# A change to a kernel

A Trainium2 kernel in raw Bass. Each change is traced through the code before it is run; then its result is given, and at the end why.

## The inputs

The reference program's inputs, by name, type and shape:

~~~text
x: float32 [64, 64, 256]
cond_256: float32 [64, 64]
L0_cond_norm_w: float32 [256, 64]
L0_cond_up_w: float32 [2048, 256]
L0_cond_down_w: float32 [256, 1024]
L1_cond_attn_gamma_w: float32 [256, 64]
L1_cond_attn_beta_w: float32 [256, 64]
L1_cond_W_q: float32 [256, 256]
L1_cond_W_k: float32 [256, 256]
L1_cond_W_v: float32 [256, 256]
L1_cond_W_o: float32 [256, 256]
L1_cond_attn_alpha_w: float32 [256, 64]
L1_cond_ffn_gamma_w: float32 [256, 64]
L1_cond_ffn_beta_w: float32 [256, 64]
L1_cond_gate_w: float32 [1024, 256]
L1_cond_hidden_w: float32 [1024, 256]
L1_cond_out_w: float32 [256, 1024]
L1_cond_out_b: float32 [256]
L1_cond_ffn_alpha_w: float32 [256, 64]
L2_cond_Wd: float32 [128, 256]
L2_cond_bd: float32 [128]
L2_cond_Wu: float32 [256, 128]
L2_cond_bu: float32 [256]
L2_cond_Wdd: float32 [32768, 64]
L2_cond_bdd: float32 [32768]
L2_cond_Wdu: float32 [32768, 64]
L2_cond_bdu: float32 [32768]
L3_cond_weight: float32 [256]
L3_cond_bias: float32 [256]
L3_cond_lin_w: float32 [256, 64]
L3_cond_lin_b: float32 [256]
~~~

## The kernel

This version passes the check below. Parts that the changes do not touch are left out, as marked.

~~~python
from contextlib import ExitStack
import concourse.bass as bass
from concourse import mybir
FP32 = mybir.dt.float32
FP32R = mybir.dt.float32r
BF16 = mybir.dt.bfloat16
ALU = mybir.AluOpType
ACT = mybir.ActivationFunctionType
AX = mybir.AxisListType
P = 128
B, L, D, C = 64, 64, 256, 64
T = B * L
DH = D // P
FF = 1024
FC = FF // P
# ... lines 16 to 20 left out
NORM, GAMMA1, BETA1, ALPHA1, GAMMA2, BETA2, ALPHA2, TAR = range(8)
NV = 8
# ... lines 23 to 33 left out
class Step:
    def __init__(self, t, k, n, turns=0):
        self.t, self.k, self.n, self.turns = t, k, n, turns
    def live(self, lag):
        return not isinstance(self.t, int) or 0 <= self.t - lag < self.n
    def first(self):
        return isinstance(self.t, int) and self.t == 0
    def last(self, lag):
        return isinstance(self.t, int) and self.t - lag == self.n - 1
    def first_tile(self, lag):
        return isinstance(self.t, int) and self.t == lag
    def at(self, lag):
        return self.t - lag if lag else self.t
    def turn(self, lag, ring):
        return (self.t - lag - self.slot(lag, ring)) // ring + 1
    def slot(self, lag, ring):
        return (self.k - lag) % ring
# ... lines 51 to 61 left out
def wait(eng, sem, count):
    if not isinstance(count, int) or count > 0:
        eng.wait_ge(sem, count)
def hold(eng, passed):
    eng.sem_inc(passed, 1)
def program(nc, io, out):
    with ExitStack() as ctx:
        def sb(name, shape, dt=FP32, c=ctx):
            return c.enter_context(nc.sbuf_tensor(name, shape, dt))
        wide = [ctx.enter_context(nc.psum_tensor(f"banks{i}", [P, 1024], FP32)) for i in range(4)]
        bank = [wide[i // 2][:, i % 2 * 512:i % 2 * 512 + 512] for i in range(8)]
        core = dict(
            x=sb("x_sb", [P, DH, T]),
            stat=sb("stat", [P, T]),
            cond=sb("cond_vectors", [P, NV, DH, B]),
            ones=sb("ones", [P, P]),
            ident=sb("ident", [P, P]),
            vecs=sb("vecs", [P, 16]),
# ... lines 80 to 88 left out
        core["mlp_sems"] = {n: ctx.enter_context(nc.semaphore("m_" + n)) for n in "xn_done h_done h_hi_done h_ready".split()}
        core["att_in"] = core["mlp_in"][:].rearrange("p h t -> p (h t)")[:, 0:DH * GT1].rearrange("p (h t) -> p h t", h=DH)
        core["att_parts"] = [[parts[0][:, :, 0:GT1]] for parts in core["mlp_parts"]]
        core["att_sems"] = {n: ctx.enter_context(nc.semaphore("att_" + n)) for n in
# ... lines 93 to 99 left out
        adapter_w = nc.dram_tensor("adapter_w", [B, P * GEN_N], FP32, kind="Internal").ap()
        base_w = nc.dram_tensor("base_w", [2, P // 2 * GEN_N], FP32, kind="Internal").ap()
        slot_loaded = [ctx.enter_context(nc.semaphore(f"slot_loaded{i}")) for i in range(T // GT3)]
# ... lines 103 to 112 left out
V_OUTB, V_BD, V_BU, V_LNW, V_LNB, V_LINB, V_EVEN, V_ODD = 0, 2, 3, 5, 7, 9, 11, 12
def attention_input(nc, pool, core, s, part):
    x, cond, stat, h, S = core["x"], core["cond"], core["stat"], core["att_in"], core["att_sems"]
# ... lines 116 to 120 left out
    if part == 0:
        pool.wait_ge(core["stat_loaded"], 16 * s.turn(0, 2))
        wait(pool, S["h_ready"], t)
        nc.gpsimd.tensor_tensor(h[:], x[:, :, bass.ds(t * GT1, GT1)], stat[:, bass.ds(t * GT1, GT1)].unsqueeze(1).to_broadcast([P, DH, GT1]),
                                ALU.mult).then_inc(S["xn_done"], 1)
    elif part == 1:
        pool.wait_ge(S["xn_done"], 2 * t + 1)
        nc.gpsimd.tensor_tensor(hb, hb, of_batches(GAMMA1), ALU.mult).then_inc(S["xn_done"], 1)
        pool.wait_ge(S["xn_done"], 2 * t + 2)
        nc.gpsimd.tensor_tensor(hb, hb, of_batches(BETA1), ALU.add).then_inc(S["h_done"], 1)
# ... lines 131 to 134 left out
    S = core["att_sems"]
    act.wait_ge(S["h_done"], t + 1)
    nc.scalar.activation(core["att_parts"][0][k], core["att_in"][:], ACT.Copy).then_inc(S["h_hi_done"], 1)
def layer0(nc, io, core, bank, sb, sem, early):
# ... lines 139 to 143 left out
    x, cond, stat, vecs, wscale, rstd0 = (core[n] for n in ("x", "cond", "stat", "vecs", "wscale", "rstd0"))
# ... lines 145 to 175 left out
    def sync_program(sp):
# ... lines 177 to 182 left out
        def load_tokens(s):
            k = s.slot(0, 4)
            sp.dma_start(tokens[:, k, :], io["x_tok"][:, bass.ds(s.at(0) * D, D)]).then_inc(tokens_loaded[k], 16)
        def load_stage(s):
            sp.dma_start(stage[:, s.slot(0, 4), :], io["w1_t"][:, bass.ds(s.at(0) * WCH, WCH)]).then_inc(
# ... lines 188 to 196 left out
        def load_again(s):
            if s.live(3):
# ... lines 199 to 201 left out
                sp.dma_start(again[:, k, :], io["x_tok"][:, bass.ds(s.at(3) * D, D)]).then_inc(again_loaded[k], 16)
        def store_rows(s):
            if s.slot(0, 4) == 0 and s.live(12):
                sp.wait_ge(Z["lines_done"], s.turn(12, 4))
                hold(sp, Z["sp_passed"])
                sp.dma_start(rstd_row[bass.ds(s.at(12) * P, 4 * P)].rearrange("(t p) -> t p", p=P), lines[:]).then_inc(Z["row_stored"], 16)
        def spread_rows(s):
            if s.slot(0, 4) == 2 and s.live(14):
# ... lines 210 to 213 left out
                sp.dma_start(stat[:, bass.ds(s.at(14) * P, 4 * P)],
                             rstd_row[bass.ds(s.at(14) * P, 4 * P)].unsqueeze(0).to_broadcast([P, 4 * P])).then_inc(stat_loaded, 16)
# ... lines 216 to 237 left out
        sp.dma_start(vecs[:, 0:13], io["vecs"]).then_inc(Z["loaded_vecs"], 16)
# ... lines 239 to 257 left out
    def split_tile(pool, s):
# ... lines 259 to 268 left out
        nc.gpsimd.tensor_tensor(xs[:, k].rearrange("p h (b l) -> p h b l", b=BT),
                                x[:, :, bass.ds(t * P, P)].rearrange("p h (b l) -> p h b l", b=BT),
                                cond[:, NORM, :, bass.ds(t * BT, BT)].unsqueeze(3).to_broadcast([P, DH, BT, L]),
                                ALU.mult).then_inc(Z["xs_done"], 1)
# ... lines 273 to 277 left out
    def row_scale(pool, s, lag):
# ... lines 279 to 281 left out
        nc.gpsimd.tensor_tensor(ss[:, column], ss[:, column], wscale[:, 3:4], ALU.add).then_inc(Z["mean_done"], 1)
# ... lines 283 to 292 left out
    def row_scales(pool, s):
        if s.slot(0, 4) == 3 and s.live(7):
# ... lines 295 to 297 left out
            nc.gpsimd.tensor_tensor(row_squares[:, group], row_squares[:, group], wscale[:, 3:4].to_broadcast([P, 4]),
                                    ALU.add).then_inc(Z["row_mean_done"], 1)
# ... lines 300 to 358 left out
    def y_transposes(pe, s):
# ... lines 360 to 362 left out
        if s.live(3):
# ... lines 364 to 366 left out
            wait(pe, Z["x_done"], s.at(3))
# ... lines 368 to 402 left out
    def square_tokens(act, s, lag):
# ... lines 404 to 407 left out
        nc.scalar.activation(squared[:], tokens[:, k, :], ACT.Square, scale=D ** -0.5,
                             accum_out=ss[:, bass.ds(t, 1)]).then_inc(Z["squared_done"], 1)
    def square_rows(act, s):
        if s.live(3):
# ... lines 412 to 415 left out
            nc.scalar.activation(squared_rows[:], y[:], ACT.Square, scale=D ** -0.5,
                                 accum_out=row_squares[:, bass.ds(t, 1)]).then_inc(Z["rows_done"], 1)
# ... lines 418 to 424 left out
    def take_x(act, s):
        take_lines(act, s)
        if s.live(4):
            act.wait_ge(Z["yt_ready"], s.at(4) + 1)
            hold(act, Z["passed"])
            nc.scalar.activation(x[:, :, bass.ds(s.at(4) * P, P)], yt_ps, ACT.Copy).then_inc(Z["x_done"], 1)
    def scalar_program(act):
        def gate(s, j):
# ... lines 433 to 437 left out
            nc.scalar.activation(gelu[:, j, :], bank[2 * j + 1][:, :], ACT.Gelu,
                                 scale=rstd0[:, bass.ds(s.at(0), 1)]).then_inc(Z["gelu_done"], 1)
# ... lines 440 to 448 left out
        def body(s):
# ... lines 450 to 464 left out
            if s.first_tile(2):
                cond_vectors(BETA2, 2, late_ps, 2)
                act.wait_ge(Z["loaded_vecs"], 32)
                for m in range(DH):
                    nc.scalar.activation(cond[:, TAR, m, :], late_ps[:, (2 * DH + m) * B:(2 * DH + m + 1) * B], ACT.Tanh,
                                         bias=vecs[:, V_LINB + m:V_LINB + m + 1]).then_inc(Z["cond_done"], 1)
# ... lines 471 to 480 left out
    def add_tokens(ve, s):
        if s.live(3):
# ... lines 483 to 488 left out
            nc.vector.scalar_tensor_tensor(out=y[:], in0=y_ps, scalar=small[:, s.slot(3, 4), 3:4], in1=again[:, k, :],
                                           op0=ALU.mult, op1=ALU.add).then_inc(Z["y_done"], 1)
    def quantise(ve, s):
        if s.live(1):
            t, k = s.at(1), s.slot(1, 2)
            ve.wait_ge(Z["small_step"], 3 * t + 3)
            nc.vector.tensor_scalar(h[:, k], h[:, k], small[:, s.slot(1, 4), 2:3], ROUND, ALU.mult, ALU.add).then_inc(Z["round_done"], 1)
# ... lines 496 to 499 left out
    def y_scale(ve, s):
        if s.live(1):
            m = small[:, s.slot(1, 4), :]
            nc.vector.tensor_scalar(m[:, 3:4], m[:, 0:1], 1e-5, wscale[:, 0:1], ALU.max, ALU.mult).then_inc(Z["y_scale_done"], 1)
    def vector_program(ve):
        flat = downq[:].rearrange("p c d -> p (c d)")
        def prepare_down():
            ve.wait_ge(Z["down_total"], 1)
            nc.vector.tensor_scalar(wscale[:, 1:2], down_ps, 1.0 / (D * FF), 1e-5, ALU.mult, ALU.max).then_inc(Z["down_step"], 1)
            ve.wait_ge(Z["down_step"], 1)
            nc.vector.tensor_scalar(wscale[:, 2:3], wscale[:, 1:2], -0.5, None, ALU.mult).then_inc(Z["down_step"], 1)
            nc.vector.tensor_scalar(wscale[:, 4:5], wscale[:, 1:2], 0.5, None, ALU.mult).then_inc(Z["down_step"], 1)
            nc.vector.tensor_scalar(wscale[:, 0:1], wscale[:, 1:2], 1.0 / 127.0, None, ALU.mult).then_inc(Z["down_step"], 1)
# ... lines 513 to 519 left out
        def gated(s, j):
# ... lines 521 to 524 left out
            nc.vector.scalar_tensor_tensor(out=h[:, k, j * 512:(j + 1) * 512], in0=bank[2 * j][:, :], scalar=rstd0[:, bass.ds(t, 1)],
                                           in1=gelu[:, j, :], op0=ALU.mult, op1=ALU.mult).then_inc(Z["h_done"], 1)
        def largest(s):
# ... lines 528 to 532 left out
            nc.vector.tensor_scalar(m[:, 1:2], m[:, 0:1], 1e-5, 1.0 / 127.0, ALU.max, ALU.mult).then_inc(Z["small_step"], 1)
# ... lines 534 to 551 left out
        nc.vector.tensor_scalar(cond[:, NORM, :, :], norm_ps.rearrange("p (h b) -> p h b", h=DH), 1.0, None, ALU.add).then_inc(Z["norm_done"], 1)
# ... lines 553 to 557 left out
        pipeline(ve, N, 4, 4, body, stop=N)
    return dict(sems=Z, sync=sync_program, gpsimd=gpsimd_program, tensor=tensor_program, scalar=scalar_program, vector=vector_program,
                w1_low=w1_low, row_scales=row_scales, row_lines=row_lines, take_lines=take_lines, down=down, y_transposes=y_transposes,
                square_rows=square_rows, take_x=take_x, add_tokens=add_tokens, quantise=quantise, y_scale=y_scale)
def mlp_input(nc, pool, core, t, k, parts):
    x, cond, stat, h, S = core["x"], core["cond"], core["stat"], core["mlp_in"], core["mlp_sems"]
# ... lines 564 to 567 left out
    if 0 in parts:
        wait(pool, S["h_ready"], t)
        nc.gpsimd.tensor_tensor(h[:], x[:, :, bass.ds(t * GT3, GT3)], stat[:, bass.ds(t * GT3, GT3)].unsqueeze(1).to_broadcast([P, DH, GT3]),
                                ALU.mult).then_inc(S["xn_done"], 1)
    if 1 in parts:
        pool.wait_ge(S["xn_done"], 2 * t + 1)
        nc.gpsimd.tensor_tensor(hb, hb, of_batches(GAMMA2), ALU.mult).then_inc(S["xn_done"], 1)
    if 2 in parts:
        pool.wait_ge(S["xn_done"], 2 * t + 2)
        nc.gpsimd.tensor_tensor(hb, hb, of_batches(BETA2), ALU.add).then_inc(S["h_done"], 1)
# ... lines 578 to 581 left out
    S = core["mlp_sems"]
    act.wait_ge(S["h_done"], t + 1)
    nc.scalar.activation(core["mlp_parts"][0][k][:], core["mlp_in"][:], ACT.Copy).then_inc(S["h_hi_done"], 1)
def layers(nc, io, core, bank, keep, early, adapter_w, base_w, slot_loaded, out):
    GTA = GT1
# ... lines 587 to 591 left out
    GTS = GT3
    GBS = GTS // L
    NS = T // GTS
    LATE = 3
    x, cond, stat, vecs, wscale = core["x"], core["cond"], core["stat"], core["vecs"], core["wscale"]
    w1 = core["w1"]
    with ExitStack() as c:
# ... lines 599 to 602 left out
        with ExitStack() as cz:
            first = layer0(nc, io, core, bank, lambda name, shape, dt=FP32: sb(name, shape, dt, cz), sem, early)
        factors, scaled = core["gen_cond"]
        mx, rsum, rec = core["softmax"]
        with ExitStack() as ca:
            ks = sb("k_sb", [P, 2, 2, GBA, 2, L], within=ca)
# ... lines 609 to 618 left out
        for part, name in enumerate(("mlp_in_hi1", "mlp_in_lo1")):
            core["mlp_parts"][part].append(sb(name, [P, DH, GTS], FP32R))
        own = [sb(f"weight_slot{i}", [P, SLOT]) for i in range(2)]
        ya = sb("y_alpha2", [P, DH, GTS])
        silu, g = sb("silu", [P, 2, GTS]), sb("g", [P, 2, GTS])
        with ExitStack() as cg:
            gs = [sb("g_hi", [P, 2, GTS], FP32R, cg), sb("g_lo", [P, 2, GTS], FP32R, cg)]
        slots = weight_slots(core, own, gen_space)
        hyper, made = (ap[:].rearrange("p (k c n) -> p k c n", k=2, c=2) for ap in gen_space)
        base, delta_bias = ya[:, 0, :], ya[:, 1, :]
        ha, hs = core["att_parts"], core["mlp_parts"]
        wide = core["wide"]
        names = ("q_ready q_done k_ready k_done v_cleared v_ready v_low_done v_high_done "
                 "s_ready max_done sub_done exp_done sum_done rec_done norm_done pt_ready pt_done pv_ready ot_hi_done "
                 "ot_done o_ready ya_done x_done sq_done ss_ready ss_ln_done ss_done base_loaded base_done base_stored").split()
        A = {n: sem("a_" + n) for n in names} | core["att_sems"]
        names = ("gate_ready hidden_ready silu_done g_done g_hi_done g_ready g_used "
                 "ya_done x_done cond_loaded factors_ready gen_done gen_copied passed").split()
        S = {n: sem("m_" + n) for n in names} | core["mlp_sems"]
        hyper_loaded, base_copied, made_stored = ([sem(f"m_{n}{i}") for i in range(2)]
                                                  for n in ("hyper_loaded", "base_copied", "made_stored"))
        ending = adapter_and_norm(nc, core, bank, sb, sem, S, g, silu, ya, adapter_w, slots, slot_loaded, out)
        block = c.enter_context(nc.Block())
        Z, N0 = first["sems"], T // P
        e32, e33, e34, e35, e36, e37 = (Step(t, t % 4, N0) for t in range(N0, N0 + 6))
        a1, a2 = (Step(t, t % 2, NA) for t in (1, 2))
        d1, d2, d3, d4 = (Step(t, t % 2, NA) for t in range(NA + 1, NA + 5))
        s1 = Step(1, 1, NS)
        def batches(ap):
            return ap.rearrange("p h (b l) -> p h b l", b=GBA)
        def of_batches(v, t):
            return cond[:, v, :, bass.ds(t * GBA, GBA)].unsqueeze(3).to_broadcast([P, DH, GBA, L])
        def value_slots(s, member, parity):
            rows = vs[L * parity:L * (parity + 1), s.slot(2, 2)]
            return rows.rearrange("p (n b) (g e f) -> p b e n g f", b=2, e=2, f=HD)[:, member, parity]
        def value_sums(s, member, parity):
            rows = bank[0 if s.first_tile(2) else 1][L * member:L * (member + 1), :]
# ... lines 656 to 658 left out
        def groups(ap):
            return ap.rearrange("p (a k) -> p a k", k=L)
        def weighted_ps(s):
            return bank[7 if s.last(3) else 6].rearrange("p (c t) -> p c t", c=2)
        def output_ps(s):
            return bank[7 if s.last(4) else 4 if s.last(3) else 0]
# ... lines 665 to 675 left out
        def _(sp):
            first["sync"](sp)
            sp.wait_ge(Z["x_done"], N0)
# ... lines 679 to 684 left out
            def body(s):
                if s.live(0):
                    k = s.slot(0, 2)
                    wait(sp, S["gen_done"], s.at(1))
                    sp.dma_start(hyper[:, k].rearrange("p h n -> p (h n)"),
                                 io["gen_t"][:, bass.ds(s.at(0) * 2 * GEN_N, 2 * GEN_N)]).then_inc(hyper_loaded[k], 16)
                    wait(sp, made_stored[k], 32 * (s.turn(0, 2) - 1))
                    for half in range(2):
                        sp.dma_start(made[B * half:B * (half + 1), k].rearrange("p q n -> p (q n)"),
                                     base_w[half:half + 1, bass.ds(s.at(0) * 2 * GEN_N, 2 * GEN_N)].to_broadcast([B, 2 * GEN_N])).then_inc(
                                         base_copied[k], 16)
                if s.live(1):
                    k = s.slot(1, 2)
                    sp.wait_ge(S["gen_copied"], s.at(1) + 1)
                    for half in range(2):
                        sp.dma_start(adapter_w[:, bass.ds(half * P // 2 * GEN_N + s.at(1) * 2 * GEN_N, 2 * GEN_N)],
# ... lines 701 to 708 left out
            sp.wait_ge(S["xn_done"], 2 * NS)
            load_weights(sp, adapter_w, slots, slot_loaded, 4)
            ending["sync"](sp)
        @block.gpsimd
        def _(pool):
            def normalise(s, two):
                if s.live(2):
# ... lines 716 to 718 left out
                    nc.gpsimd.tensor_tensor(pu, pu, rec[:, two, :].unsqueeze(2).to_broadcast([P, 16, L]),
                                            ALU.mult).then_inc(A["norm_done"], 1)
            def residual(s):
                if s.live(4):
                    t = s.at(4)
                    xt = x[:, :, bass.ds(t * GTA, GTA)]
                    pool.wait_ge(A["ya_done"], t + 1)
                    hold(pool, A["passed"])
                    nc.gpsimd.tensor_tensor(xt, xt, ya1[:], ALU.add).then_inc(A["x_done"], 1)
            def attention_body(s):
# ... lines 729 to 740 left out
                if s.first_tile(3):
                    first["row_scales"](pool, e35)
                if s.first_tile(4):
                    pool.wait_ge(A["base_loaded"], 32)
                    nc.gpsimd.tensor_scalar(delta_bias, delta_bias, 0.1, None, ALU.mult).then_inc(A["base_done"], 1)
                    pool.wait_ge(A["base_done"], 1)
                    nc.gpsimd.tensor_tensor(base, base, delta_bias, ALU.add).then_inc(A["base_done"], 1)
            def swiglu_body(s):
                if s.live(0):
                    t = s.at(0)
                    pool.wait_ge(A["x_done"], NA)
                    pool.wait_ge(A["ss_ln_done"], NA - LATE + 1 if s.last(0) else 2 * t + 2)
                    wait(pool, S["hidden_ready"], FC * s.at(1) if s.live(2) else 0)
                    hold(pool, S["passed"])
                    mlp_input(nc, pool, core, t, s.slot(0, 2), (0, 1, 2, 3))
# ... lines 756 to 758 left out
            attention_input(nc, pool, core, Step(1, 1, 1), 2)
            attention_input(nc, pool, core, Step(2, 0, 1), 0)
            attention_input(nc, pool, core, Step(2, 0, 1), 1)
            first["w1_low"](pool, e32)
            first["w1_low"](pool, e33)
            attention_input(nc, pool, core, Step(2, 0, 1), 2)
# ... lines 765 to 773 left out
            pipeline(pool, NS, 2, 2, swiglu_body, start=1)
            ending["gpsimd"](pool)
        @block.tensor
        def _(pe):
# ... lines 778 to 786 left out
            def queries(s):
                if s.first_tile(1):
                    project(s, W1_Q, bank[5], "q_ready")
                elif s.live(1):
                    wait(pe, A["sub_done"], PAIRS * s.at(2) + 1)
                    project(s, W1_Q, bank[2], "q_ready")
            def keys(s):
                if s.live(1):
# ... lines 795 to 798 left out
                    project(s, W1_K, bank[1], "k_ready")
            def values(s):
# ... lines 801 to 803 left out
                if not s.first_tile(1):
                    pe.wait_ge(A["k_done"], s.at(1) + 1)
                for pair in range(2):
                    for n, (a, b) in enumerate(SPLITS):
                        for d in range(DH):
                            last = nc.tensor.matmul(bank[0 if s.first_tile(1) else 1][:, pair * D:(pair + 1) * D],
# ... lines 810 to 813 left out
            def scores(s):
# ... lines 815 to 820 left out
                if s.first_tile(5):
                    pe.wait_ge(Z["lines_done"], N0 // 4)
                wait(pe, A["ss_done"], s.at(5) if s.live(6) else 0)
                for pair in range(2):
                    for m in range(2):
                        at = (pair * 2 + m) * P
                        for member in range(2):
                            b = pair * 2 + member
                            for r in range(UNITS):
                                rows = slice(32 * r, 32 * r + 32)
                                last = nc.tensor.matmul(bank[2 + r][L * member:L * (member + 1), at:at + P],
                                                        qs[rows, k, m, b * L:(b + 1) * L],
# ... lines 833 to 835 left out
            def transposes(s, two):
# ... lines 837 to 843 left out
                if two == 0 and s.first_tile(3):
                    pe.wait_ge(Z["x_done"], N0)
                for r in range(2):
                    for n in range(4):
                        last = nc.tensor.transpose(bank[6 + r][:, n * P:(n + 1) * P], p[:, 2 * two + r, n * P:(n + 1) * P], core["ident"][:])
                last.then_inc(A["pt_ready"], 1)
            def weighted_values(s):
# ... lines 851 to 856 left out
                for pair in range(2):
                    for m in range(2):
                        for member in range(2):
                            b = pair * 2 + member
                            for j in range(UNITS):
                                head = (m * 4 + j) * 32
                                last = nc.tensor.matmul(o_ps[32 * j:32 * j + 32, m, b * L:(b + 1) * L],
                                                        vs[:, k, b, head:head + 32],
                                                        pt[:, k, j, pair * 2 + m, member * L:(member + 1) * L],
                                                        start=True, stop=True)
                last.then_inc(A["pv_ready"], 1)
            def squares(s):
                if s.live(5):
                    ps = bank[5 if s.last(3) else 4 if s.last(4) or s.last(5) else 3]
# ... lines 871 to 876 left out
            def output(s):
                if s.live(4):
                    ps = output_ps(s)
                    pe.wait_ge(A["ot_done"], s.at(4) + 1)
                    wait(pe, A["ya_done"], s.at(4))
# ... lines 882 to 888 left out
            def attention_body(s):
# ... lines 890 to 893 left out
                if s.first_tile(4):
# ... lines 895 to 901 left out
            def hidden_chunk(s, f):
                if not s.live(1):
                    return
                k, u = s.slot(1, 2), s.at(1) * FC + f
# ... lines 906 to 908 left out
                for i, (w, ready) in enumerate(((W1_G, "gate_ready"), (W1_H, "hidden_ready"))):
                    for n, (a, b) in enumerate(SPLITS):
                        for d in range(DH):
                            at = w + d * FF + f * P
                            last = nc.tensor.matmul(bank[2 * (f % 2) + i][:, :], w1[a][:, at:at + P], hs[b][k][:, d, :],
                                                    start=n == d == 0, stop=n == 2 and d == DH - 1)
                    last.then_inc(S[ready], 1)
            def out_chunk(s, f, lag):
                if not s.live(lag):
                    return
                pe.wait_ge(S["g_ready"], s.at(lag) * FC + f + 1)
                if f == 0:
                    wait(pe, S["ya_done"], DH * s.at(lag))
                for m in range(DH):
                    for n, (a, b) in enumerate(SPLITS):
                        at = W1_OUT + f * D + m * P
                        last = nc.tensor.matmul(bank[5 + m][:, :], w1[a][:, at:at + P], gs[b][:, f % 2, :],
                                                start=f == n == 0, stop=f == FC - 1 and n == 2)
                last.then_inc(S["g_used"], 1)
            def generate(s, f):
# ... lines 929 to 932 left out
                if f == 5 and s.first_tile(1):
# ... lines 934 to 939 left out
                for chunk, ps in enumerate((bank[4], bank[7])):
# ... lines 941 to 945 left out
            def swiglu_body(s, start=0):
                for f in range(start, FC):
                    hidden_chunk(s, f)
                    generate(s, f)
                    out_chunk(s, (f - 1) % FC, 1 if f else 2)
# ... lines 951 to 972 left out
            pe.wait_ge(A["ya_done"], NA - 2)
# ... lines 974 to 987 left out
            pe.wait_ge(A["ya_done"], NA - 1)
# ... lines 989 to 997 left out
            swiglu_body(s1, 5)
            pipeline(pe, NS, 2, 2, swiglu_body, start=2, stop=NS + 1)
            ending["first_down"](pe)
            swiglu_body(Step(NS + 1, 1, NS))
            ending["tensor"](pe)
        @block.scalar
        def _(act):
# ... lines 1005 to 1017 left out
            def rstd(s):
                if s.live(5):
                    st = stat[:, bass.ds(s.at(5) * GTA, GTA)]
                    act.wait_ge(A["ss_ready"], s.at(5) + 1)
                    hold(act, A["passed"])
                    nc.scalar.activation(st, bank[3][:, 0:GTA], ACT.Ln, scale=1.0 / D, bias=wscale[:, 3:4]).then_inc(A["ss_done"], 1)
# ... lines 1024 to 1026 left out
            def keep_squares(t):
                act.wait_ge(A["ss_ready"], t + 1)
                nc.scalar.activation(stat[:, t * GTA:(t + 1) * GTA], bank[5 if t == NA - LATE else 4][:, 0:GTA], ACT.Copy).then_inc(A["ss_done"], 1)
# ... lines 1030 to 1043 left out
            def take_keys(s):
                if s.live(1):
                    act.wait_ge(A["k_ready"], s.at(1) + 1)
                    wait(act, A["s_ready"], UNITS * (s.at(1) - 1) if s.live(3) else 0)
                    for parity in range(2):
                        ins = nc.scalar.activation(ks[:, s.slot(1, 2)].rearrange("p c b e k -> p (c b) e k")[:, :, parity, :],
                                                   bank[1].rearrange("p (a k) -> p a k", k=L), ACT.Copy,
                                                   scale=vecs[:, V_EVEN + parity:V_EVEN + parity + 1])
                    ins.then_inc(A["k_done"], 1)
            def take_queries(s):
                if s.live(1):
                    act.wait_ge(A["q_ready"], s.at(1) + 1)
                    ps = bank[5] if s.first_tile(1) else bank[2]
# ... lines 1057 to 1062 left out
            def square(s):
                if s.live(4):
                    act.wait_ge(A["x_done"], s.at(4) + 1)
                    wait(act, A["ss_ready"], s.at(4))
                    hold(act, A["passed"])
                    nc.scalar.activation(sq[:], x[:, :, bass.ds(s.at(4) * GTA, GTA)], ACT.Square).then_inc(A["sq_done"], 1)
            def attention_body(s):
                take_values(s)
                if s.first_tile(3):
# ... lines 1072 to 1083 left out
                if s.first_tile(4):
# ... lines 1085 to 1087 left out
            def gate(s, f):
                u = s.at(1) * FC + f
                act.wait_ge(S["gate_ready"], u + 1)
                wait(act, S["g_done"], u - 1 if s.live(2) or f >= 2 else 0)
                nc.scalar.activation(silu[:, f % 2, :], bank[2 * (f % 2)][:, :], ACT.Silu).then_inc(S["silu_done"], 1)
            def gated_high(s, f):
                u = s.at(1) * FC + f
                act.wait_ge(S["g_done"], u + 1)
                wait(act, S["g_used"], u - 1 if s.live(2) or f >= 2 else 0)
                nc.scalar.activation(gs[0][:, f % 2, :], g[:, f % 2, :], ACT.Copy).then_inc(S["g_hi_done"], 1)
            def swiglu_body(s, start=0):
                for f in range(start, FC):
                    if s.live(1):
                        gate(s, f)
                        gated_high(s, f)
                    if f == 3 and s.live(0):
                        wait(act, S["hidden_ready"], FC * s.at(1) if s.live(2) else 0)
                        mlp_input_high(nc, act, core, s.at(0), s.slot(0, 2))
                    if f == 5 and s.first_tile(2):
                        late_rstd()
# ... lines 1108 to 1156 left out
            swiglu_body(s1, 5)
            pipeline(act, NS, 2, 2, swiglu_body, start=2)
            ending["scalar"](act)
        @block.vector
        def _(ve):
            def maxima(s, two):
                if s.live(2):
# ... lines 1164 to 1170 left out
                    nc.vector.tensor_tensor(groups(pair_of(p, two)), sc, mx[:, two, :].unsqueeze(2).to_broadcast([P, 16, L]),
                                            ALU.subtract).then_inc(A["sub_done"], 1)
            def sums(s, two):
                if s.live(2):
# ... lines 1175 to 1177 left out
                    nc.vector.tensor_reduce(rsum[:, two, :], groups(pair_of(p, two)), AX.X, ALU.add).then_inc(A["sum_done"], 1)
# ... lines 1179 to 1192 left out
            def scaled_output(s):
                if s.live(4):
                    t = s.at(4)
                    ve.wait_ge(A["o_ready"], t + 1)
                    wait(ve, A["x_done"], t)
                    nc.vector.tensor_tensor(batches(ya1[:]), batches(output_ps(s).rearrange("p (h t) -> p h t", h=DH)),
                                            of_batches(ALPHA1, t), ALU.mult).then_inc(A["ya_done"], 1)
            def attention_body(s):
                take_values(s)
                maxima(s, 0)
                maxima(s, 1)
                scaled_output(s)
                sums(s, 0)
                sums(s, 1)
                output_low(s)
            def gated(s, f):
                u = s.at(1) * FC + f
                ve.wait_ge(S["silu_done"], u + 1)
                ve.wait_ge(S["hidden_ready"], u + 1)
                wait(ve, S["g_ready"], u - 1 if s.live(2) or f >= 2 else 0)
                nc.vector.tensor_tensor(g[:, f % 2, :], bank[2 * (f % 2) + 1][:, :], silu[:, f % 2, :],
                                        ALU.mult).then_inc(S["g_done"], 1)
# ... lines 1215 to 1232 stand in the diff
                        turn, first = calls(s)[f]
                        k = first % 2
                        ve.wait_ge(S["gen_done"], call_number(turn, first) + 1)
                        ve.wait_ge(base_copied[k], 32 * uses_before(turn, first) + 32)
# ... lines 1237 to 1247 stand in the diff
            ve.wait_ge(A["v_cleared"], 1)
            take_values(a2)
            first["add_tokens"](ve, e33)
            maxima(a2, 0)
            maxima(a2, 1)
            first["add_tokens"](ve, e34)
            sums(a2, 0)
            sums(a2, 1)
            pipeline(ve, NA, 5, 2, attention_body, start=3, stop=NA + 1)
            ve.wait_ge(S["cond_loaded"], 16)
            nc.vector.tensor_scalar(scaled[:], factors[:], 0.1, None, ALU.mult).then_inc(S["factors_ready"], 1)
            attention_body(d1)
            gated(s1, 0)
            gated(s1, 1)
            scaled_output(d2)
            output_low(d2)
            gated(s1, 2)
            gated(s1, 3)
            scaled_output(d3)
            gated(s1, 4)
# ... lines 1268 to 1275 stand in the diff
        sp.dma_start(slots[t][part].rearrange("p (b n) -> p b n", n=GEN_N),
                     adapter_w[b:b + GB3 // 2, :].rearrange("b (r n) -> r b n", r=P)).then_inc(slot_loaded[t], 16)
def adapter_and_norm(nc, core, bank, sb, sem, swiglu, g, silu, ya, adapter_w, slots, slot_loaded, out):
    TILES = T // GT3
    PIECES = [(t, t * GT3, GT3) for t in range(TILES - 1)] + [(TILES - 1, T - GT3 + i * GT3 // 2, GT3 // 2) for i in range(2)]
    N = len(PIECES)
    x, vecs, cond, wscale = core["x"], core["vecs"], core["cond"], core["wscale"]
    inner, log_var = core["mlp_in"][:, 0], core["mlp_in"][:, 1]
    xc, sq = (silu, g), ya
    sums = sb("sums", [P, 2, GT3])
    x_sum, sq_sum = sums[:, 0], sums[:, 1]
    gain, shift = sb("gain", [P, DH]), sb("shift", [P, DH, B])
    names = ("down_ready inner_done up_ready x_done x_sum_done mean_ready xc_done sq_done sq_sum_done var_ready ln_done rstd_done "
             "norm_done out_done stored prep").split()
    S = {n: sem("d_" + n) for n in names}
    down_ps, up_ps, mean_ps, var_ps, rstd_ps = bank[4], (bank[7], bank[0]), bank[1], bank[2], (bank[3], bank[5])
    def piece(t, m):
        _, at, width = PIECES[t]
# ... lines 1294 to 1296 left out
    def batches(t):
        _, at, w = PIECES[t]
        return [(b, (b * L - at)) for b in range(at // L, (at + w) // L)]
    def by_batch(ap, t):
        return ap.rearrange("p (b l) -> p b l", l=L)
    def weight(t, b, which, half, col):
        tile, b = PIECES[t][0], b % GB3
        at = (b % (GB3 // 2)) * GEN_N + (which * DH + half) * BN + 64 * col
        return slots[tile][b // (GB3 // 2)][:, at:at + 64]
    def sync_program(sp):
        for t in range(5, TILES):
            sp.wait_ge(S["down_ready"], 2 * t - 9)
            load_weights(sp, adapter_w, slots, slot_loaded, t)
    def scalar_program(act):
        nc.scalar.preload_act_table_set("natural_log_exp_and_others")
        def body(s):
# ... lines 1313 to 1323 left out
            if s.live(3):
                t = s.at(3)
                _, at, w = PIECES[t]
                for m in range(DH):
                    act.wait_ge(S["out_done"], DH * t + m + 1)
                    act.dma_start(out[:, m, at:at + w], piece(t, m)).then_inc(S["stored"], 16)
        act.wait_ge(swiglu["ya_done"], DH * TILES)
# ... lines 1331 to 1333 left out
    def down(pe, t):
        pe.wait_ge(slot_loaded[PIECES[t][0]], 32)
        pe.wait_ge(swiglu["x_done"], PIECES[t][0] + 1)
        wait(pe, S["inner_done"], t)
        for b, at in batches(t):
            for d in range(DH):
                for col in range(2):
                    last = nc.tensor.matmul(down_ps[64 * col:64 * col + 64, at:at + L], weight(t, b, 0, d, col),
                                            x[:, d, b * L:(b + 1) * L], start=d == 0, stop=d == DH - 1)
        last.then_inc(S["down_ready"], 1)
    def first_down(pe):
        pe.wait_ge(swiglu["gen_copied"], GEN_CALLS)
        down(pe, 0)
    def add_partitions(ps, rows, w):
        for at in range(0, w, GT3 // 2):
            last = nc.tensor.matmul(ps[:, at:at + GT3 // 2], core["ones"][:], rows[:, at:at + GT3 // 2], start=True, stop=True)
        return last
    def tensor_program(pe):
        def body(s):
            if s.live(1):
                t = s.at(1)
                pe.wait_ge(S["inner_done"], t + 1)
                wait(pe, S["x_done"], DH * t)
                for m in range(DH):
                    for b, at in batches(t):
                        for col in range(2):
                            last = nc.tensor.matmul(up_ps[m][64 * col:64 * col + 64, at:at + L], weight(t, b, 1, m, col),
                                                    inner[:, at:at + L], start=True, stop=True)
# ... lines 1362 to 1374 left out
        pe.wait_ge(swiglu["g_done"], TILES * FC)
        pipeline(pe, N, 2, N, body, start=1)
    def gpsimd_program(pool):
        def body(s):
            if s.live(2):
                t, w = s.at(2), width(s.at(2))
                pool.wait_ge(S["sq_done"], DH * (t + 1))
                wait(pool, S["var_ready"], t)
                nc.gpsimd.tensor_tensor(sq_sum[:, 0:w], sq[:, 0, 0:w], sq[:, 1, 0:w], ALU.add).then_inc(S["sq_sum_done"], 1)
            if s.live(1):
                t, w = s.at(1), width(s.at(1))
                pool.wait_ge(S["x_done"], DH * (t + 1))
                wait(pool, S["mean_ready"], t)
                nc.gpsimd.tensor_tensor(x_sum[:, 0:w], piece(t, 0), piece(t, 1), ALU.add).then_inc(S["x_sum_done"], 1)
            if s.live(3):
                t, k, w = s.at(3), s.at(3) % 2, width(s.at(3))
                first, count = batches(t)[0][0], w // L
                for m in range(DH):
                    pool.wait_ge(S["norm_done"], DH * t + m + 1)
# ... lines 1394 to 1400 stand in the diff
            lnb, lnw = (vecs[:, v + m:v + m + 1] for v in (V_LNB, V_LNW))
            nc.gpsimd.tensor_scalar(shift[:, m, :], cond[:, TAR, m, :], lnb, lnw, ALU.add, ALU.mult).then_inc(S["prep"], 1)
            pool.wait_ge(S["prep"], 3 + 2 * m)
            nc.gpsimd.tensor_scalar(shift[:, m, :], shift[:, m, :], lnb, None, ALU.add).then_inc(S["prep"], 1)
        pipeline(pool, N, 3, N, body)
    def relu(ve, t):
        w = width(t)
        ve.wait_ge(S["down_ready"], t + 1)
        wait(ve, S["up_ready"], t)
        nc.vector.tensor_scalar(inner[:, 0:w], down_ps[:, 0:w], vecs[:, V_BD:V_BD + 1], 0.0, ALU.add,
                                ALU.max).then_inc(S["inner_done"], 1)
# ... lines 1412 to 1418 stand in the diff
                for m in range(DH):
                    ve.wait_ge(S["up_ready"], t + 1)
                    nc.vector.scalar_tensor_tensor(out=piece(t, m), in0=up_ps[m][:, 0:w], scalar=vecs[:, V_BU + m:V_BU + m + 1],
                                                   in1=piece(t, m), op0=ALU.add, op1=ALU.add).then_inc(S["x_done"], 1)
            if s.live(3):
                t, k, w = s.at(3), s.at(3) % 2, width(s.at(3))
                ve.wait_ge(S["rstd_done"], t + 1)
                for m in range(DH):
                    nc.vector.scalar_tensor_tensor(out=xc[k][:, m, 0:w], in0=xc[k][:, m, 0:w], scalar=gain[:, m:m + 1],
# ... lines 1428 to 1438 stand in the diff
        pipeline(ve, N, 3, N, body, start=1)
    return dict(sync=sync_program, scalar=scalar_program, tensor=tensor_program, gpsimd=gpsimd_program, vector=vector_program,
                first_down=first_down, first_relu=first_relu)
def layouts(a):
    import numpy as np
    def t_halves(w):
        n, k = w.shape
        return w.T.reshape(k // P, P, n).transpose(1, 0, 2)
    def flat(w):
        return w.reshape(P, -1)
    def col(v):
        return v.reshape(-1, P).T
    x = np.asarray(a["x"]).reshape(T, D)
    g = {k: np.asarray(v) for k, v in a.items()}
    parity = (np.arange(P) // HD) % 2
    io = {
# ... lines 1455 to 1460 left out
        "vecs": np.concatenate([col(g["L1_cond_out_b"]), col(g["L2_cond_bd"]), col(g["L2_cond_bu"]),
# ... lines 1462 to 1478 left out
def kernel(**inputs):
# ... lines 1480 to 1488 left out
    return got.transpose(2, 1, 0).reshape(B, L, D)
~~~

## The check

Each version is built for the chip and then run in the instruction-level simulator with its race detector on. The run must end, and the outputs must be finite and agree with the reference within bounds. A version can fail by a data race, a semaphore race, a deadlock, NaN or inf, wrong values, a read of memory that it has not written, or a refusal by the build. The simulator fills memory that was never written with NaN and refuses most reads of bytes that still belong to an earlier tile. The race detector takes semaphore waits and drains, with what follows from them, as order. Queue order serves between TensorE's matmuls and transposes, except in the row-tile case below; on another engine it does not order a compute instruction's write after an earlier compute instruction's read, whatever the distance. It also counts as data races, when nothing orders them, two engines on one PSUM bank and 32-partition quadrant, reads included; two matmuls from different row tiles of one tiling mode into one bank and quadrant; and two Pool instructions in which different Q7 cores both read or both write the same 16 partitions, the cores being counted from each operand's start partition. A wait on an engine's compute instruction covers its earlier compute instructions. Most reads of SBUF or PSUM bytes last written under another tensor's name are refused, padding included.

## Change 1, to the kernel above

~~~diff
--- before.py
+++ after.py
@@ -1215,18 +1215,27 @@
                 ve.wait_ge(S["g_hi_done"], u + 1)
                 nc.vector.tensor_tensor(gs[1][:, f % 2, :], g[:, f % 2, :], gs[0][:, f % 2, :].bitcast(FP32),
                                         ALU.subtract).then_inc(S["g_ready"], 1)
+            def scaled_mlp(s):
+                if s.live(2):
+                    t = s.at(2)
+                    ve.wait_ge(S["g_used"], FC * t + FC)
+                    wait(ve, S["x_done"], t)
+                    for m in range(DH):
+                        nc.vector.scalar_tensor_tensor(out=ya[:, m, :].rearrange("p (b l) -> p b l", b=GBS),
+                                                       in0=bank[5 + m][:, :].rearrange("p (b l) -> p b l", b=GBS),
+                                                       scalar=vecs[:, V_OUTB + m:V_OUTB + m + 1],
+                                                       in1=cond[:, ALPHA2, m, bass.ds(t * GBS, GBS)].unsqueeze(2).to_broadcast([P, GBS, L]),
+                                                       op0=ALU.add, op1=ALU.mult).then_inc(S["ya_done"], 1)
+            def mlp_residual(s):
+                if s.live(2):
+                    t = s.at(2)
+                    ve.wait_ge(S["ya_done"], 2 * t + 2)
+                    xt = x[:, :, bass.ds(t * GTS, GTS)]
+                    nc.vector.tensor_tensor(xt, xt, ya[:], ALU.add).then_inc(S["x_done"], 1)
             def swiglu_body(s, start=0):
                 for f in range(start, FC):
-                    if f == 1 and s.live(2):
-                        t = s.at(2)
-                        ve.wait_ge(S["g_used"], FC * t + FC)
-                        wait(ve, S["x_done"], t)
-                        for m in range(DH):
-                            nc.vector.scalar_tensor_tensor(out=ya[:, m, :].rearrange("p (b l) -> p b l", b=GBS),
-                                                           in0=bank[5 + m][:, :].rearrange("p (b l) -> p b l", b=GBS),
-                                                           scalar=vecs[:, V_OUTB + m:V_OUTB + m + 1],
-                                                           in1=cond[:, ALPHA2, m, bass.ds(t * GBS, GBS)].unsqueeze(2).to_broadcast([P, GBS, L]),
-                                                           op0=ALU.add, op1=ALU.mult).then_inc(S["ya_done"], 1)
+                    if f == 1:
+                        scaled_mlp(s)
                     if s.live(1):
                         gated(s, f)
                     if s.live(1) and f in calls(s):
@@ -1237,11 +1246,8 @@
                         for chunk, ps in enumerate((bank[4], bank[7])):
                             ins = nc.vector.tensor_tensor(made[:, k, chunk, :], made[:, k, chunk, :], ps[:, :], ALU.add)
                         ins.then_inc(S["gen_copied"], 1)
-                    if f == 3 and s.live(2):
-                        t = s.at(2)
-                        ve.wait_ge(S["ya_done"], 2 * t + 2)
-                        xt = x[:, :, bass.ds(t * GTS, GTS)]
-                        nc.vector.tensor_tensor(xt, xt, ya[:], ALU.add).then_inc(S["x_done"], 1)
+                    if f == 3:
+                        mlp_residual(s)
             first["vector"](ve)
             first["quantise"](ve, e32)
             first["y_scale"](ve, e32)
@@ -1268,8 +1274,8 @@
             swiglu_body(s1, 5)
             pipeline(ve, NS, 2, 2, swiglu_body, start=2, stop=NS + 1)
             ending["first_relu"](ve)
-            swiglu_body(Step(NS + 1, 1, NS))
-            ending["vector"](ve)
+            scaled_mlp(Step(NS + 1, 1, NS))
+            ending["vector"](ve, lambda: mlp_residual(Step(NS + 1, 1, NS)))
 def load_weights(sp, adapter_w, slots, slot_loaded, t):
     for part in range(2):
         b = t * GB3 + part * GB3 // 2
@@ -1394,7 +1400,6 @@
                     nc.gpsimd.tensor_tensor(by_batch(piece(t, m), t), by_batch(xc[k][:, m, 0:w], t),
                                             shift[:, m, first:first + count].unsqueeze(2).to_broadcast([P, count, L]),
                                             ALU.add).then_inc(S["out_done"], 1)
-        pool.wait_ge(swiglu["g_used"], TILES * FC)
         nc.gpsimd.memset(wscale[:, 2:3], LN_EPS).then_inc(S["prep"], 1)
         nc.gpsimd.tensor_tensor(gain[:], vecs[:, V_LNW:V_LNW + DH], vecs[:, V_LNW:V_LNW + DH], ALU.mult).then_inc(S["prep"], 1)
         for m in range(DH):
@@ -1412,7 +1417,7 @@
     def first_relu(ve):
         ve.wait_ge(swiglu["h_ready"], TILES)
         relu(ve, 0)
-    def vector_program(ve):
+    def vector_program(ve, last_residual):
         def body(s):
             if s.live(1):
                 t, w = s.at(1), width(s.at(1))
@@ -1428,11 +1433,13 @@
                                                    in1=rstd_ps[k][:, 0:w], op0=ALU.mult, op1=ALU.mult).then_inc(S["norm_done"], 1)
             if s.live(0):
                 relu(ve, s.at(0))
+            if s.first_tile(1):
+                last_residual()
             if s.live(1):
                 t, k, w = s.at(1), s.at(1) % 2, width(s.at(1))
                 ve.wait_ge(S["mean_ready"], t + 1)
-                wait(ve, S["out_done"], DH * (t - 1))
                 for m in range(DH):
+                    wait(ve, S["out_done"], DH * (t - 2) + m + 1)
                     nc.vector.scalar_tensor_tensor(out=xc[k][:, m, 0:w], in0=mean_ps[:, 0:w], scalar=-1.0 / D,
                                                    in1=piece(t, m), op0=ALU.mult, op1=ALU.add).then_inc(S["xc_done"], 1)
         ve.wait_ge(S["prep"], 6)
~~~

### Trace

1. The diff, in order.
 - Vector `swiglu_body`: the f == 1 block becomes `scaled_mlp` (banks 5 and 6, `ya`, `cond`, `g_used`, `x_done`, `ya_done`), and the f == 3 block becomes `mlp_residual` (`x`, `ya`, `x_done`).
 - Vector tail: `swiglu_body(Step(NS + 1, 1, NS))` becomes `scaled_mlp`, with the residual handed to `ending["vector"]` as a callable.
 - Pool ending: `pool.wait_ge(swiglu["g_used"], TILES * FC)` is removed ahead of the memset of `wscale[:, 2:3]` and the writes of `gain` and `shift`.
 - Ending `vector_program`: takes `last_residual` and runs it at `s.first_tile(1)`, after `relu`.
 - The `out_done` wait before `xc` goes from `DH * (t - 1)` once per piece to `DH * (t - 2) + m + 1` per half.

2. The two helpers. Bodies and waits match the removed blocks, and `scaled_mlp` still sits before `gated(s, 1)`. In the tail Step(9), `live(1)` asks for 8 < 8 and is false, so `gated` did nothing there. Only the tile-7 scale and residual remained. `scaled_mlp` waits `g_used` >= 8 * 7 + 8 = 64 and `x_done` >= 7. PE issues its own Step(9) after `first_down`, giving the 64th `g_used`. `first_down` needs `gen_copied`, `slot_loaded[0]` and `x_done` >= 1, none of which depends on this tail. The tail is the same work, split.

3. Is the late residual a deadlock? Ending vector starts at step 1, `first_relu` having done piece 0. At step 1, `relu(1)` waits `down_ready` >= 2 and `up_ready` >= 1. `down(pe, 1)` needs the MLP's `x_done` >= 2, long met. Only pieces 7 and 8 need `x_done` >= 8, and `last_residual` supplies that in step 1. The scalar ending waits `ya_done` >= 16, which `scaled_mlp` gives without the residual. No cycle appears among the printed waits.

4. Does the ending overwrite `ya` before the residual reads it? `sq` is `ya`. Squares of piece 0 follow that piece's `xc_done`, issued by Vector after `last_residual` in the same body. The check says a wait on an engine's compute instruction covers its earlier compute instructions. The square's own wait is in omitted lines, but it consumes `xc`, and nothing in the diff touches it. The residual also waits `ya_done` >= 16 for its own operand. This hazard is not where trouble shows.

5. The `out_done` count. `xc[k]` has two buffers, so piece t reuses that of piece t-2. Pool adds `out_done` once per piece and half, in order, so half m of piece t-2 is number 2(t-2)+m+1. For t = 0 and 1 the count is at most 0 and `wait` emits nothing. For t = 2, m = 0 it is 1; for t = 8, m = 1 it is 14. Each is exactly the read of `xc[k][:, m]` that must end first. The per-half count is sufficient.

6. The removed Pool wait. Which order went with `g_used` >= 64? `g_used` is incremented by the last matmul of `out_chunk`, which reads `gs[b][:, f % 2, :]`. So the wait held the prep writes behind every reader of `gs`. The writes now free are `wscale[:, 2:3]`, `gain` and `shift`.

7. `wscale[:, 2:3]`: the printed writer is layer 0's `prepare_down`. Pool's swiglu body has already waited `x_done` >= NA of the attention, well after that layer. That byte range alone offers no clear conflict.

8. `gain` and `shift`: do their bytes belong to anything still live? The allocation lines read
 `with ExitStack() as cg:` / `gs = [sb("g_hi", [P, 2, GTS], FP32R, cg), sb("g_lo", [P, 2, GTS], FP32R, cg)]`,
 and `cg` closes at once. The kernel goes on using `gs` after its space has gone back. Next on `sb` comes `adapter_and_norm`: `sums = sb("sums", [P, 2, GT3])`, then `gain` and `shift`. `weight_slots`, called between, is handed `own` and `gen_space` but no `sb`. With GT3 = GTS = 512, `g_hi` and `g_lo` are 2 * 512 * 4 = 4096 bytes per partition each, and `sums` is 4096. Stacked in order, `sums` lies on `g_hi`, `gain` (8 bytes) at the start of `g_lo`, and `shift` (2 * 64 * 4 = 512 bytes) just after it. Padding would not carry them out of `g_lo`. They thus fall in the f-even half of `g_lo`. The scope exists to give this reuse, and the removed wait was the guard for it.

9. Is another order left? Pool's last live swiglu trip is t = 7: it waits `x_done` >= NA, `ss_ln_done`, `hidden_ready` >= FC * 6 = 48, `h_ready` >= 7 and its own `xn_done`. `hidden_ready` at 48 means tiles 0 to 5 have hidden chunks computed; tile 6 is in progress and tile 7 has not begun its chunks. The later pipeline trips do nothing for Pool, since the body is guarded by `s.live(0)`. Then `ending["gpsimd"]` runs the memset and the gain product with no wait.

10. The counterpart accesses. For tiles 6 and 7 Vector still runs `nc.vector.tensor_tensor(gs[1][:, f % 2, :], ...)` with f = 0, 2, 4, 6, and PE still reads `gs[b][:, f % 2, :]`. Neither waits on `prep` before that; Vector's `ve.wait_ge(S["prep"], 6)` is in the ending. Tile 7's even chunks cannot even start before Pool has made that tile's input, so Pool's writes sit beside them with no edge. In the overview page of the Trainium skill, engines run in parallel and synchronise only through semaphores. So Pool's `gain` and `shift` writes and Vector's `g_lo` writes are unordered, and PE's reads likewise.

11. Consequences beyond the race: later `g_lo` writes would leave other data in `gain`, and the norm would then read bytes last written under another name. That is met after the writes have already collided. `sums` itself is written by Pool only after the ending's `x_done`, behind Vector's wait for `g_used` 64, so it stays ordered.

12. Ranking. Steps 2 to 5 hold up. Step 10 is a conflict on every schedule, since tile 7's `g_lo` writes have no semaphore path from the prep writes. The wrong-name read of step 11 comes later. The forecast is a data race between Pool's prep of `gain`/`shift` and the `g_lo` traffic of the last tiles.

Verdict before the run: it fails with a data race (chance of passing: 7 in 100).

### Result

The version failed with a data race.

~~~text
RaceCondition: Single-core race (core 0)
WRITE(gain) without proper synchronization with prior op READ(g_lo) which is PE instruction #4267, but this WRITE is only synchronized with PE instructions through #4262.
Prior Instruction I-4733 :  PE Matmult out=[dt.float32@banks3_set:[[1024, 128], [1, 512]]] in=[dt.float32r@g_lo_set:[[1024, 128], [1, 512]], dt.float32r@w1_hi_set+6784:[[8192, 128], [1, 128]]] start_tensor_calc=False stop_tensor_calc=False tile_size=(128, 128) tile_position=(0, 0) 
Current Instruction I-1308 :  PL TensorTensor out=[dt.float32@gain_set:[[2, 128], [1, 2]]] in=[dt.float32@vecs_set+5:[[16, 128], [1, 2]], dt.float32@vecs_set+5:[[16, 128], [1, 2]]] op=AluOpType.mult  update:S[d_prep]++1
~~~

## Trying a fix

Steps 6 to 10 found it: `gain`'s product, I-1308, overwrites `g_lo` bytes that PE matmul I-4733, #4267, reads; Pool's order reaches only PE #4262. The removed `g_used` line is the fault. Restored ahead of the prep, it covers `shift` too, without needing extra space.

~~~diff
--- before.py
+++ after.py
@@ -1401,4 +1401,5 @@
                                             shift[:, m, first:first + count].unsqueeze(2).to_broadcast([P, count, L]),
                                             ALU.add).then_inc(S["out_done"], 1)
+        pool.wait_ge(swiglu["g_used"], TILES * FC)
         nc.gpsimd.memset(wscale[:, 2:3], LN_EPS).then_inc(S["prep"], 1)
         nc.gpsimd.tensor_tensor(gain[:], vecs[:, V_LNW:V_LNW + DH], vecs[:, V_LNW:V_LNW + DH], ALU.mult).then_inc(S["prep"], 1)
~~~

Count 64 comes from the last `out_chunk`, so every PE read of `gs`, and the Vector writes those reads waited for, precede the prep. No new cycle: PE reaches 64 without `prep`, and Vector's `scaled_mlp` already waits for 64. The split helpers, late residual and per-half `out_done` waits stay. The remaining risk is a second fault in the late residual, hidden so far by the race and perhaps resting on left-out lines. Chance of passing: 90 in 100.

The patched version passed the check.

The pass confirms that the restored line closes the race and adds no deadlock in the simulator; the patched version was not run on a chip. It cures the fault and gives up the early prep, one part of the change. The memset of `wscale[:, 2:3]` waits too; placing the wait just before the `gain` product would free it, which no run tested.

## Why change 1 failed

Bytes given back by a closed scope may be written under a new tensor's name only if that write is ordered against each of the old tensor's accesses to them. Before the change, `g_used` at 64 protected them: it comes with tile 7's final `out_chunk`, and a wait on a compute instruction covers that engine's earlier compute instructions. A chip could be harmed: the Trainium skill's overview page calls unsynchronised access by parallel engines a real hazard. Constants and operand can corrupt each other (not run).

The trace in hindsight. The forecast of a data race was right, by the true cause. Step 8 decided it: closing `cg` puts `gain` on `g_lo`; step 10 found no edge to the last tiles' reads.

Step 9 rests on printed waits, and `mlp_input`'s fourth part is left out. Reaching PE #4262 suggests a later point than `hidden_ready` 48, likely 52 by way of `h_hi_done`. If so, step 10's Vector writes for tile 6, f = 0 and 2, and PE's reads for its f = 0 were already ordered, while tile 7's were not.

Step 4 leaned on the left-out wait of the square. The passing run bears out steps 3 to 5 in the simulator. The patched version restores the wait ahead of the memset, so it does not test the early write of `wscale[:, 2:3]` that step 7 weighs. The wrong-name read of step 11 cannot arise there, since its prep follows the `g_lo` accesses.

To carry over. When a change drops a wait ahead of writes to late-allocated tensors, check which closed allocation scope their bytes came from, and whether another path of semaphore waits or drains orders those writes after the old tensor's last read and write of those bytes.
